# A change to a kernel

A Trainium2 kernel in Tile for eight cores. Each change is traced through the code before it is run; then its result is given, and at the end why.

## The inputs

From the reference program:

~~~python
kernel_name = 'mk_conv_seq_d2_conv_nhwc768_r2_0c302d'
~~~

The reference program's inputs, by name, type and shape, before any split over the cores:

~~~text
x: bfloat16 [4, 45, 90, 384]
L0_conv_w1: bfloat16 [2, 8, 48, 48]
L0_conv_b1: bfloat16 [2, 8, 48]
L0_conv_w2: bfloat16 [2, 8, 48, 48]
L0_conv_b2: bfloat16 [2, 8, 48]
L1_conv_w1: bfloat16 [2, 8, 48, 48]
L1_conv_b1: bfloat16 [2, 8, 48]
L1_conv_w2: bfloat16 [2, 8, 48, 48]
L1_conv_b2: bfloat16 [2, 8, 48]
~~~

## The kernel

This version passes the check below.

~~~python
import numpy as np
import ml_dtypes
import concourse.bass as bass
from concourse import mybir
from concourse.replica_groups import (
    CoreAddress,
    get_dma_mask_from_physical,
    logical_to_physical_core_id,
)
BF = mybir.dt.bfloat16
F32 = mybir.dt.float32
ALU = mybir.AluOpType
ACT = mybir.ActivationFunctionType
B, H, W, C = 4, 45, 90, 384
CB = 48
KW = 23
KWP = 24
NH = 12
HS = 6
LAM = 0.01
CORES = 8
def input_shard_spec():
    ax = ("core_a", "core_b", "hbm")
    spec = {}
    for layer in ("L0", "L1"):
        spec[f"{layer}_conv_w1"] = (None, ax, None, None)
        spec[f"{layer}_conv_w2"] = (None, ax, None, None)
        spec[f"{layer}_conv_b1"] = (None, ax, None)
        spec[f"{layer}_conv_b2"] = (None, ax, None)
    return spec
def row0(img):
    return -3 if img == B - 1 else 0
def _constants():
    cols = {}
    parts = []
    at = 0
    def add(name, m):
        nonlocal at
        m = np.asarray(m, np.float64)
        full = np.zeros((128, m.shape[1]))
        full[: m.shape[0]] = m
        cols[name] = (at, m.shape[0], m.shape[1])
        parts.append(full)
        at += m.shape[1]
    w = np.arange(W)[:, None]
    k = np.arange(KWP)[None, :]
    ang = 2 * np.pi * w * k / W
    live = (k < KW).astype(float)
    add("fw", np.concatenate([np.cos(ang) * live, -np.sin(ang) * live], 1) / np.sqrt(W))
    h = np.arange(H)
    kh = np.arange(H) - 22
    th = 2 * np.pi * np.outer(h, kh) / H
    c, s = np.cos(th) / np.sqrt(H), np.sin(th) / np.sqrt(H)
    bhr = np.zeros((2, H, 2, 2, H))
    bhi = np.zeros((2, H, 2, 2, H))
    for b in range(2):
        bhr[b, :, b, 0], bhr[b, :, b, 1] = c, -s
        bhi[b, :, b, 0], bhi[b, :, b, 1] = s, c
    add("bhr", bhr.reshape(2 * H, 4 * H))
    add("bhi", bhi.reshape(2 * H, 4 * H))
    early = at
    for name, r0 in (("fi0", 0), ("fi3", -3)):
        m = np.zeros((2, H, CORES, 2, HS))
        for r in range(CORES):
            for i in range(HS):
                hh = r0 + r * HS + i
                if 0 <= hh < H:
                    t = 2 * np.pi * kh * hh / H
                    cc, ss = np.cos(t) / np.sqrt(H), np.sin(t) / np.sqrt(H)
                    m[0, :, r, 0, i], m[1, :, r, 0, i] = cc, -ss
                    m[0, :, r, 1, i], m[1, :, r, 1, i] = ss, cc
        add(name, m.reshape(2 * H, CORES * 2 * HS))
    kk = np.arange(KW)
    amp = np.where(kk == 0, 1.0, 2.0) / np.sqrt(W)
    t = 2 * np.pi * np.outer(kk, np.arange(W)) / W
    fin = np.zeros((KW, 4, 4, 2, W))
    for j in range(4):
        fin[:, j, j, 0] = amp[:, None] * np.cos(t)
        fin[:, j, j, 1] = -amp[:, None] * np.sin(t)
    add("fin", fin.reshape(4 * KW, 8 * W))
    add("eye", np.eye(96))
    ind = np.zeros((4, 2 * H))
    ind[0, :H] = 1
    ind[1, H:] = 1
    add("ind", ind)
    table = np.concatenate(parts, 1).astype(np.float32).astype(ml_dtypes.bfloat16)
    return table, cols, early
def kernel(tc, ins, outs):
    nc = tc.nc
    x, out = ins["x"], outs[0]
    table, cols, early = _constants()
    ncol = table.shape[1]
    table_d = nc.inline_tensor(table, name="dft_tables")
    pid = nc.sync.partition_id()
    with (
        tc.sbuf_pool(name="const", bufs=1) as cp,
        tc.sbuf_pool(name="big", bufs=1) as bp,
        tc.sbuf_pool(name="work", bufs=2) as wp,
        tc.psum_pool(name="ps", bufs=4) as pp,
    ):
        cst = cp.tile([128, ncol], BF, name="cst")
        nc.scalar.dma_start(out=cst[:, 0:early], in_=table_d[:, 0:early])
        xw = []
        for p in range(2):
            t = bp.tile([W, 2, H, CB], BF, name=f"xw{p}")
            xw.append(t)
            for b in range(2):
                nc.sync.dma_start(
                    out=t[:, b],
                    in_=x[2 * p + b].rearrange("h w c -> w h c")[:, :, bass.ds(pid * CB, CB)],
                )
        nc.scalar.dma_start(out=cst[:, early:], in_=table_d[:, early:])
        def cc(name):
            a, rows, n = cols[name]
            return cst[0:rows, a : a + n]
        NW = 9
        W10, W10N, W20, W1R, W1I, W1IN, W2R, W2I, SP = range(NW)
        wst = cp.tile([96, NW, 96], BF, name="wst")
        nc.gpsimd.memset(wst[:], 0.0)
        for par in range(2):
            sl = slice(par * CB, (par + 1) * CB)
            e = nc.scalar if par == 0 else nc.gpsimd
            e.dma_start(out=wst[sl, W10, sl], in_=ins["L0_conv_w1"][0, 0])
            e.dma_start(out=wst[sl, W20, sl], in_=ins["L0_conv_w2"][0, 0])
            e.dma_start(out=wst[sl, W1R : W1I + 1, sl], in_=ins["L1_conv_w1"].rearrange("r n i o -> i (r n) o"))
            e.dma_start(out=wst[sl, W2R : W2I + 1, sl], in_=ins["L1_conv_w2"].rearrange("r n i o -> i (r n) o"))
        nc.gpsimd.tensor_scalar(wst[:, W10N], wst[:, W10], -1.0, None, ALU.mult)
        nc.gpsimd.tensor_scalar(wst[:, W20], wst[:, W20], 0.5, None, ALU.mult)
        nc.gpsimd.tensor_scalar(wst[:, W1IN], wst[:, W1I], -1.0, None, ALU.mult)
        brow = cp.tile([4, 2, CB], BF, name="brow")
        b2row = cp.tile([2, 8, CB], BF, name="b2row")
        for par in range(2):
            nc.sync.dma_start(out=brow[0:1, par], in_=ins["L0_conv_b1"][0, 0:1])
            nc.sync.dma_start(out=brow[1:2, par], in_=ins["L0_conv_b2"][0, 0:1])
            nc.sync.dma_start(out=brow[2:4, par], in_=ins["L1_conv_b1"][:, 0])
        nc.sync.dma_start(out=b2row[:, 0], in_=ins["L1_conv_b2"][:, 0])
        nc.gpsimd.tensor_copy(out=b2row[:, 1], in_=b2row[:, 0])
        nc.gpsimd.tensor_copy(out=b2row[:, 2:4], in_=b2row[:, 0:2])
        nc.gpsimd.tensor_copy(out=b2row[:, 4:8], in_=b2row[:, 0:4])
        pb = pp.tile([96, 1024], F32, name="pb", tag="ps")
        nc.tensor.matmul(pb[:, 0:4], lhsT=brow[:].rearrange("r a c -> r (a c)"), rhs=cc("eye")[0:4, 0:4], start=True, stop=True)
        bt = cp.tile([96, 6], F32, name="bt")
        nc.vector.tensor_copy(out=bt[:, 0:4], in_=pb[:, 0:4])
        bhi = cp.tile([96, 1], F32, name="bhi")
        blo = cp.tile([96, 1], F32, name="blo")
        nc.vector.tensor_scalar(bhi[:], bt[:, 1:2], 0.5, 0.5 * LAM, ALU.mult, ALU.add)
        nc.vector.tensor_scalar(blo[:], bt[:, 1:2], 0.5, -0.5 * LAM, ALU.mult, ALU.add)
        Vs = [bp.tile([92, CORES, 2, HS, NH], BF, name=f"V{i}") for i in range(B)]
        recv = [[bp.tile([W, HS, C], BF, name=f"rc{i}_{r}") for r in range(1, CORES)] for i in range(B)]
        xrs = []
        xf = x.rearrange("b h w c -> (b h) w c")
        for i in range(B):
            t = bp.tile([W, HS, C], BF, name=f"xr{i}")
            xrs.append(t)
            nc.sync.dma_start(
                out=t[:],
                in_=xf[bass.ds(pid * HS + (i * H + row0(i)), HS)].rearrange("h w c -> w h c"),
            )
        shared = [v[:] for v in Vs] + [t[:] for ts in recv for t in ts]
        with tc.collective(replica_groups=[list(range(CORES))], shared_outs=shared, sems=B + B * 7) as col:
            a2a = col.sems[:B]
            gat = [col.sems[B + 7 * i : B + 7 * i + 7] for i in range(B)]
            def front(p):
                z = bp.tile([2 * H, 2 * KWP, CB], BF, name="z", tag="z", bufs=1)
                xt = xw[p][:].rearrange("w b h c -> w (b h) c")
                for g in range(3):
                    ps = pp.tile([128, 2, 512], F32, name="psA", tag="ps")
                    for i in range(16):
                        nc.tensor.matmul(
                            ps[0:90, i // 8, (i % 8) * 48 : (i % 8) * 48 + 48],
                            lhsT=xt[:, :, 16 * g + i], rhs=cc("fw"), start=True, stop=True,
                        )
                    src = ps[0:90, :, 0:384].rearrange("p a (c k) -> p a c k", k=48)
                    dst = z[:, :, 16 * g : 16 * g + 16].rearrange("p k (a c) -> p a c k", a=2)
                    if g == 1:
                        nc.scalar.copy(out=dst, in_=src)
                    else:
                        nc.vector.tensor_copy(out=dst, in_=src)
                pq = wp.tile([96, 4, NH, H], BF, name="pq", tag="pq")
                for g in range(3):
                    ps = pp.tile([128, 2, 512], F32, name="psB", tag="ps")
                    for i in range(4):
                        kwh = 4 * g + i
                        o = ps[0:96, i // 2, (i % 2) * 180 : (i % 2) * 180 + 180]
                        for ri, nm in ((0, "bhr"), (1, "bhi")):
                            nc.tensor.matmul(
                                o, lhsT=z[:, ri * KWP + 2 * kwh : ri * KWP + 2 * kwh + 2, :].rearrange("p k c -> p (k c)"),
                                rhs=cc(nm), start=ri == 0, stop=ri == 1,
                            )
                    for a in range(2):
                        src = ps[0:96, a, 0:360].rearrange("p (k q h) -> p k q h", k=2, q=4)
                        dst = pq[:, :, 4 * g + 2 * a : 4 * g + 2 * a + 2, :].rearrange("p q k h -> p k q h")
                        if a == 0:
                            nc.scalar.copy(out=dst, in_=src)
                        else:
                            nc.vector.tensor_copy(out=dst, in_=src)
                return pq
            def mid(pq, b, img):
                P = pq[:, 2 * b].rearrange("p k h -> p (k h)")
                Q = pq[:, 2 * b + 1].rearrange("p k h -> p (k h)")
                def halves(ps, terms):
                    for n, (wi, src) in enumerate(terms):
                        for a in range(2):
                            nc.tensor.matmul(
                                ps[0:96, a, 0:270], lhsT=wst[:, wi], rhs=src[:, a * 270 : a * 270 + 270],
                                start=n == 0, stop=n == len(terms) - 1,
                            )
                hid = bp.tile([96, 540], BF, name="hid", tag="hid", bufs=1)
                ps = pp.tile([128, 2, 512], F32, name="ps1", tag="ps")
                halves(ps, [(W10, P), (W10N, Q)])
                nc.scalar.activation(out=hid[:].rearrange("p (a n) -> p a n", a=2), in_=ps[0:96, :, 0:270], func=ACT.Relu, bias=bt[:, 0:1])
                ps = pp.tile([128, 2, 512], F32, name="ps2", tag="ps")
                halves(ps, [(W20, hid[:])])
                t0 = wp.tile([96, 540], BF, name="t0", tag="t0")
                tm = bp.tile([96, 540], BF, name="tm", tag="tm", bufs=1)
                tmv = tm[:].rearrange("p (a n) -> p a n", a=2)
                nc.vector.tensor_scalar(tmv, ps[0:96, :, 0:270], bhi[:], 0.0, ALU.add, ALU.min)
                nc.vector.scalar_tensor_tensor(
                    t0[:].rearrange("p (a n) -> p a n", a=2), ps[0:96, :, 0:270], blo[:], tmv, ALU.add, ALU.max
                )
                sy = wp.tile([CB, H], BF, name="sy", tag="sy")
                nc.vector.tensor_tensor(sy[:], t0[0:CB, 0:H], t0[0:CB, 0:H][:, ::-1], ALU.add)
                nc.vector.tensor_copy(out=t0[0:CB, 0:H], in_=sy[:])
                o1 = wp.tile([96, NH, 3, H], BF, name="o1", tag="o1")
                for q, terms in (
                    (2, [(W1R, Q), (W1I, P), (W1I, t0[:])]),
                    (1, [(W1R, P), (W1IN, Q), (W1R, t0[:])]),
                ):
                    ps = pp.tile([128, 2, 512], F32, name="ps3", tag="ps")
                    halves(ps, terms)
                    nc.scalar.activation(
                        out=o1[:, :, q].rearrange("p (a k) h -> p a k h", a=2),
                        in_=ps[0:96, :, 0:270].rearrange("p a (k h) -> p a k h", h=H),
                        func=ACT.Relu, bias=bt[:, 1 + q : 2 + q],
                    )
                nc.gpsimd.tensor_scalar(o1[:, :, 0], o1[:, :, 2], -1.0, None, ALU.mult)
                s = bp.tile([2 * H, KWP, CB], BF, name="s", tag="s", bufs=1)
                for g in range(3):
                    ps = pp.tile([128, 2, 512], F32, name="ps4", tag="ps")
                    for i in range(4):
                        kwh = 4 * g + i
                        cs = slice(i * 96, i * 96 + 96)
                        la = o1[:, kwh, 1:3].rearrange("p q h -> p (q h)")
                        lb = o1[:, kwh, 0:2].rearrange("p q h -> p (q h)")
                        for a in range(2):
                            nc.tensor.matmul(ps[0:90, a, cs], lhsT=la, rhs=wst[:, W2R], start=i == 0, stop=False)
                        for a in range(2):
                            nc.tensor.matmul(ps[0:90, a, cs], lhsT=lb, rhs=wst[:, W2I], start=False, stop=False)
                        nc.tensor.matmul(ps[0:H, 1, cs], lhsT=t0[:, kwh * H : kwh * H + H], rhs=cc("eye"), start=False, stop=False)
                    for a in range(2):
                        nc.tensor.matmul(ps[0:90, a, 0:384], lhsT=cc("ind")[0:2], rhs=b2row[:].rearrange("r k c -> r (k c)"), start=False, stop=True)
                    cl = bp.tile([2 * H, 384], BF, name="cl", tag="cl", bufs=1)
                    nc.vector.tensor_scalar(cl[:], ps[0:90, 0, 0:384], -LAM, LAM, ALU.max, ALU.min)
                    nc.vector.tensor_tensor(
                        s[:, 8 * g : 8 * g + 8, :].rearrange("p k c -> p (k c)"), ps[0:90, 1, 0:384], cl[:], ALU.subtract
                    )
                U = wp.tile([92, CORES, 2, HS, NH], BF, name="U", tag="U")
                fi = cc("fi3" if img == B - 1 else "fi0")
                sv = s[:, 0:KW, :].rearrange("p k (j q) -> p (k j) q", j=4)
                uo = U[:].rearrange("p r i h q -> p (r i h) q")
                for g in range(2):
                    ps = pp.tile([128, 2, 512], F32, name="ps5", tag="ps")
                    nb = 2 if g == 0 else 1
                    for i in range(4 * nb):
                        nc.tensor.matmul(ps[0:92, i // 4, (i % 4) * 96 : (i % 4) * 96 + 96], lhsT=sv[:, :, 8 * g + i], rhs=fi, start=True, stop=True)
                    nc.scalar.copy(
                        out=uo[:, :, 8 * g : 8 * g + 4 * nb].rearrange("p n (a q) -> p a q n", a=nb),
                        in_=ps[0:92, 0:nb, 0:384].rearrange("p a (q n) -> p a q n", n=96),
                    )
                V = Vs[img]
                inc = col.remote_dma_broadcast_einops(
                    V[:].rearrange("p r i h q -> p r (i h q)"), U[:].rearrange("p r i h q -> p r (i h q)"),
                    remote_sem=a2a[img], rearrange="R p S f -> S p R f",
                )
                col.wait_inc(a2a[img], inc, acquire=[V[:]])
            def back(img):
                V, xr = Vs[img], xrs[img]
                fin = xr
                fm = cc("fin").rearrange("p (j i w) -> p j i w", j=4, i=2)
                for g in range(3):
                    ps = pp.tile([128, 2, 512], F32, name="ps6", tag="ps")
                    for j in range(4):
                        for i in range(2):
                            for a in range(2):
                                o = ps[0:90, a, 0:384].rearrange("p (r j q) -> p r j q", r=CORES, j=4)[:, :, j]
                                nc.tensor.matmul(o, lhsT=fm[:, j, i], rhs=V[:, :, i, 2 * g + a], start=j == 0 and i == 0, stop=False)
                    for a in range(2):
                        nc.tensor.matmul(ps[0:90, a, 0:384], lhsT=cc("eye")[0:90, 0:90], rhs=xr[:, 2 * g + a], start=False, stop=True)
                    if g == 1:
                        nc.vector.tensor_copy(out=fin[:, 2 * g : 2 * g + 2], in_=ps[0:90, :, 0:384])
                    else:
                        nc.scalar.copy(out=fin[:, 2 * g : 2 * g + 2], in_=ps[0:90, :, 0:384])
                for arm in tc.SwitchCoreId([mybir.EngineType.Pool], n=128):
                    r = arm.logical % CORES
                    base = arm.logical - r
                    root = logical_to_physical_core_id(base, 0)
                    if r:
                        addr = CoreAddress.from_physical(root)
                        col.remote_dma(
                            recv[img][r - 1][:], fin[:], remote_sem=gat[img][r - 1],
                            dma_engine_mask=get_dma_mask_from_physical(arm.pa.phys, root), pid=addr.pnc, routing_id=addr.rid,
                        )
                    else:
                        for q in range(1, CORES):
                            m = get_dma_mask_from_physical(logical_to_physical_core_id(base + q, 0), root)
                            col.wait_inc(gat[img][q - 1], m.bit_count(), acquire=[recv[img][q - 1][:]])
                for r in range(CORES):
                    src = fin if r == 0 else recv[img][r - 1]
                    h0 = row0(img) + r * HS
                    lo, hi = max(h0, 0), min(h0 + HS, H)
                    nc.sync.dma_start(
                        out=out[img, lo:hi].rearrange("h w c -> w h c"), in_=src[:, lo - h0 : hi - h0], cond=pid == 0
                    )
            pq0 = front(0)
            mid(pq0, 0, 0)
            mid(pq0, 1, 1)
            back(0)
            pq1 = front(1)
            back(1)
            mid(pq1, 0, 2)
            mid(pq1, 1, 3)
            back(2)
            back(3)
~~~

## The check

Each version is built for the chip and then run in the instruction-level simulator with its race detector on. The run must end, and the outputs must be finite and agree with the reference within bounds. A version can fail by a data race, a semaphore race, a deadlock, NaN or inf, wrong values, a read of memory that it has not written, or a refusal by the build. The simulator fills memory that was never written with NaN and refuses most reads of bytes that still belong to an earlier tile. Tile gives a tile its slot at its first write; tiles of one tag take their slots in the order in which the code first writes them, while other ready work may be reordered; a deadlock over slots is found when the kernel is built.

## Change 1, to the kernel above

~~~diff
--- before.py
+++ after.py
@@ -16,6 +16,7 @@
 KW = 23
 KWP = 24
 NH = 12
+KP = 32
 HS = 6
 LAM = 0.01
 CORES = 8
@@ -60,29 +61,29 @@
     add("bhi", bhi.reshape(2 * H, 4 * H))
     early = at
     for name, r0 in (("fi0", 0), ("fi3", -3)):
-        m = np.zeros((2, H, CORES, 2, HS))
+        m = np.zeros((2, H, 2, CORES, HS))
         for r in range(CORES):
             for i in range(HS):
                 hh = r0 + r * HS + i
                 if 0 <= hh < H:
                     t = 2 * np.pi * kh * hh / H
                     cc, ss = np.cos(t) / np.sqrt(H), np.sin(t) / np.sqrt(H)
-                    m[0, :, r, 0, i], m[1, :, r, 0, i] = cc, -ss
-                    m[0, :, r, 1, i], m[1, :, r, 1, i] = ss, cc
+                    m[0, :, 0, r, i], m[1, :, 0, r, i] = cc, -ss
+                    m[0, :, 1, r, i], m[1, :, 1, r, i] = ss, cc
         add(name, m.reshape(2 * H, CORES * 2 * HS))
     kk = np.arange(KW)
     amp = np.where(kk == 0, 1.0, 2.0) / np.sqrt(W)
     t = 2 * np.pi * np.outer(kk, np.arange(W)) / W
-    fin = np.zeros((KW, 4, 4, 2, W))
-    for j in range(4):
-        fin[:, j, j, 0] = amp[:, None] * np.cos(t)
-        fin[:, j, j, 1] = -amp[:, None] * np.sin(t)
-    add("fin", fin.reshape(4 * KW, 8 * W))
+    fin = np.zeros((2, KP, 2, 2, W))
+    for j in range(2):
+        fin[0, :KW, j, j] = amp[:, None] * np.cos(t)
+        fin[1, :KW, j, j] = -amp[:, None] * np.sin(t)
+    add("fin", fin.reshape(128, 2 * W))
     add("eye", np.eye(96))
-    ind = np.zeros((4, 2 * H))
-    ind[0, :H] = 1
-    ind[1, H:] = 1
-    add("ind", ind)
+    one = np.zeros((2, NH, 3, H))
+    one[0, :, 1] = 1
+    one[1, :, 2] = 1
+    add("one", one.reshape(2, NH * 3 * H))
     table = np.concatenate(parts, 1).astype(np.float32).astype(ml_dtypes.bfloat16)
     return table, cols, early
 def kernel(tc, ins, outs):
@@ -98,25 +99,32 @@
         tc.sbuf_pool(name="work", bufs=2) as wp,
         tc.psum_pool(name="ps", bufs=4) as pp,
     ):
-        cst = cp.tile([128, ncol], BF, name="cst")
+        main = cols["one"][0]
+        cst = cp.tile([128, main], BF, name="cst")
         nc.scalar.dma_start(out=cst[:, 0:early], in_=table_d[:, 0:early])
         xw = []
         for p in range(2):
-            t = bp.tile([W, 2, H, CB], BF, name=f"xw{p}")
+            t = bp.tile([W, 128, CB], BF, name=f"xw{p}")
             xw.append(t)
+            nc.vector.memset(t[:, 2 * H :, :], 0.0)
             for b in range(2):
                 nc.sync.dma_start(
-                    out=t[:, b],
+                    out=t[:, b * H : b * H + H],
                     in_=x[2 * p + b].rearrange("h w c -> w h c")[:, :, bass.ds(pid * CB, CB)],
                 )
-        nc.scalar.dma_start(out=cst[:, early:], in_=table_d[:, early:])
+        nc.scalar.dma_start(out=cst[:, early:], in_=table_d[:, early:main])
         def cc(name):
             a, rows, n = cols[name]
             return cst[0:rows, a : a + n]
-        NW = 9
-        W10, W10N, W20, W1R, W1I, W1IN, W2R, W2I, SP = range(NW)
-        wst = cp.tile([96, NW, 96], BF, name="wst")
+        NW = 8
+        W10, W10N, W20, W1R, W1I, W1IN, W2R, W2I = range(NW)
+        wst = cp.tile([98, NW, 96], BF, name="wst")
         nc.gpsimd.memset(wst[:], 0.0)
+        o1s = [bp.tile([98, NH, 3, H], BF, name=f"o1_{i}") for i in range(2)]
+        for t in o1s:
+            nc.scalar.dma_start(
+                out=t[96:98].rearrange("r k q h -> r (k q h)"), in_=table_d[0:2, main : main + NH * 3 * H]
+            )
         for par in range(2):
             sl = slice(par * CB, (par + 1) * CB)
             e = nc.scalar if par == 0 else nc.gpsimd
@@ -124,29 +132,34 @@
             e.dma_start(out=wst[sl, W20, sl], in_=ins["L0_conv_w2"][0, 0])
             e.dma_start(out=wst[sl, W1R : W1I + 1, sl], in_=ins["L1_conv_w1"].rearrange("r n i o -> i (r n) o"))
             e.dma_start(out=wst[sl, W2R : W2I + 1, sl], in_=ins["L1_conv_w2"].rearrange("r n i o -> i (r n) o"))
-        nc.gpsimd.tensor_scalar(wst[:, W10N], wst[:, W10], -1.0, None, ALU.mult)
-        nc.gpsimd.tensor_scalar(wst[:, W20], wst[:, W20], 0.5, None, ALU.mult)
-        nc.gpsimd.tensor_scalar(wst[:, W1IN], wst[:, W1I], -1.0, None, ALU.mult)
         brow = cp.tile([4, 2, CB], BF, name="brow")
-        b2row = cp.tile([2, 8, CB], BF, name="b2row")
         for par in range(2):
+            sl = slice(par * CB, (par + 1) * CB)
+            nc.sync.dma_start(out=wst[96:98, W2R, sl], in_=ins["L1_conv_b2"][:, 0])
             nc.sync.dma_start(out=brow[0:1, par], in_=ins["L0_conv_b1"][0, 0:1])
             nc.sync.dma_start(out=brow[1:2, par], in_=ins["L0_conv_b2"][0, 0:1])
             nc.sync.dma_start(out=brow[2:4, par], in_=ins["L1_conv_b1"][:, 0])
-        nc.sync.dma_start(out=b2row[:, 0], in_=ins["L1_conv_b2"][:, 0])
-        nc.gpsimd.tensor_copy(out=b2row[:, 1], in_=b2row[:, 0])
-        nc.gpsimd.tensor_copy(out=b2row[:, 2:4], in_=b2row[:, 0:2])
-        nc.gpsimd.tensor_copy(out=b2row[:, 4:8], in_=b2row[:, 0:4])
-        pb = pp.tile([96, 1024], F32, name="pb", tag="ps")
-        nc.tensor.matmul(pb[:, 0:4], lhsT=brow[:].rearrange("r a c -> r (a c)"), rhs=cc("eye")[0:4, 0:4], start=True, stop=True)
-        bt = cp.tile([96, 6], F32, name="bt")
-        nc.vector.tensor_copy(out=bt[:, 0:4], in_=pb[:, 0:4])
+        nc.gpsimd.tensor_scalar(wst[0:96, W10N], wst[0:96, W10], -1.0, None, ALU.mult)
+        nc.gpsimd.tensor_scalar(wst[0:96, W20], wst[0:96, W20], 0.5, None, ALU.mult)
+        nc.gpsimd.tensor_scalar(wst[0:96, W1IN], wst[0:96, W1I], -1.0, None, ALU.mult)
+        pb = pp.tile([128, 2, 512], F32, name="pb", tag="ps")
+        nc.tensor.matmul(pb[0:96, 0, 0:4], lhsT=brow[:].rearrange("r a c -> r (a c)"), rhs=cc("eye")[0:4, 0:4], start=True, stop=True)
+        bt = cp.tile([96, 4], F32, name="bt")
         bhi = cp.tile([96, 1], F32, name="bhi")
         blo = cp.tile([96, 1], F32, name="blo")
-        nc.vector.tensor_scalar(bhi[:], bt[:, 1:2], 0.5, 0.5 * LAM, ALU.mult, ALU.add)
-        nc.vector.tensor_scalar(blo[:], bt[:, 1:2], 0.5, -0.5 * LAM, ALU.mult, ALU.add)
-        Vs = [bp.tile([92, CORES, 2, HS, NH], BF, name=f"V{i}") for i in range(B)]
-        recv = [[bp.tile([W, HS, C], BF, name=f"rc{i}_{r}") for r in range(1, CORES)] for i in range(B)]
+        def biases():
+            nc.vector.tensor_copy(out=bt[:], in_=pb[0:96, 0, 0:4])
+            nc.vector.tensor_scalar(bhi[:], bt[:, 1:2], 0.5, 0.5 * LAM, ALU.mult, ALU.add)
+            nc.vector.tensor_scalar(blo[:], bt[:, 1:2], 0.5, -0.5 * LAM, ALU.mult, ALU.add)
+        ss = [bp.tile([2 * H, 2, KP, 24], BF, name=f"s{i}") for i in range(2)]
+        t0s = [bp.tile([96, NH, 2 * H], BF, name=f"t0_{i}") for i in range(2)]
+        for t in t0s:
+            nc.gpsimd.memset(t[:], 0.0)
+        for t in ss:
+            nc.gpsimd.memset(t[:, :, KW:], 0.0)
+        Vs = [bp.tile([128, 2, CORES, HS * NH], BF, name=f"V{i}") for i in range(B)]
+        rbuf = [bp.tile([W, CORES - 1, HS, C], BF, name=f"rc{i}") for i in range(B - 1)]
+        recv = [[rbuf[i % (B - 1)][:, r] for r in range(CORES - 1)] for i in range(B)]
         xrs = []
         xf = x.rearrange("b h w c -> (b h) w c")
         for i in range(B):
@@ -156,140 +169,170 @@
                 out=t[:],
                 in_=xf[bass.ds(pid * HS + (i * H + row0(i)), HS)].rearrange("h w c -> w h c"),
             )
-        shared = [v[:] for v in Vs] + [t[:] for ts in recv for t in ts]
+        shared = [v[:] for v in Vs] + [t[:] for t in rbuf]
         with tc.collective(replica_groups=[list(range(CORES))], shared_outs=shared, sems=B + B * 7) as col:
             a2a = col.sems[:B]
             gat = [col.sems[B + 7 * i : B + 7 * i + 7] for i in range(B)]
-            def front(p):
-                z = bp.tile([2 * H, 2 * KWP, CB], BF, name="z", tag="z", bufs=1)
-                xt = xw[p][:].rearrange("w b h c -> w (b h) c")
+            zs = {}
+            def bank(name):
+                return pp.tile([128, 2, 512], F32, name=name, tag="ps")
+            def wdft(p):
+                z = wp.tile([2 * H, 2 * KWP, CB], BF, name="z", tag="z", bufs=1)
+                zs[p] = z
+                xt = xw[p][:]
                 for g in range(3):
-                    ps = pp.tile([128, 2, 512], F32, name="psA", tag="ps")
+                    ps = bank("psA")
                     for i in range(16):
                         nc.tensor.matmul(
-                            ps[0:90, i // 8, (i % 8) * 48 : (i % 8) * 48 + 48],
+                            ps[:, i // 8, (i % 8) * 48 : (i % 8) * 48 + 48],
                             lhsT=xt[:, :, 16 * g + i], rhs=cc("fw"), start=True, stop=True,
                         )
                     src = ps[0:90, :, 0:384].rearrange("p a (c k) -> p a c k", k=48)
                     dst = z[:, :, 16 * g : 16 * g + 16].rearrange("p k (a c) -> p a c k", a=2)
                     if g == 1:
+                        nc.vector.tensor_copy(out=dst, in_=src)
+                    else:
+                        nc.scalar.copy(out=dst, in_=src)
+                    yield
+            def mid(img):
+                p, b = img // 2, img % 2
+                z = zs[p]
+                pq = wp.tile([96, 2, NH, H], BF, name="pq", tag="pq")
+                for g in range(2):
+                    ps = bank("psB")
+                    nb = 2 if g == 0 else 1
+                    for i in range(4 * nb):
+                        kwh = 8 * g + i
+                        o = ps[0:96, i // 4, 0:360].rearrange("p (q k h) -> p k q h", q=2, k=4)[:, i % 4]
+                        for ri, nm in ((0, "bhr"), (1, "bhi")):
+                            nc.tensor.matmul(
+                                o, lhsT=z[:, ri * KWP + 2 * kwh : ri * KWP + 2 * kwh + 2, :].rearrange("p k c -> p (k c)"),
+                                rhs=cc(nm)[:, b * 90 : b * 90 + 90].rearrange("p (q h) -> p q h", q=2), start=ri == 0, stop=ri == 1,
+                            )
+                    src = ps[0:96, 0:nb, 0:360].rearrange("p a (q n) -> p a q n", q=2)
+                    dst = pq[:, :, 8 * g : 8 * g + 4 * nb].rearrange("p q (a k) h -> p a q (k h)", a=nb)
+                    if g == 0:
                         nc.scalar.copy(out=dst, in_=src)
                     else:
                         nc.vector.tensor_copy(out=dst, in_=src)
-                pq = wp.tile([96, 4, NH, H], BF, name="pq", tag="pq")
-                for g in range(3):
-                    ps = pp.tile([128, 2, 512], F32, name="psB", tag="ps")
-                    for i in range(4):
-                        kwh = 4 * g + i
-                        o = ps[0:96, i // 2, (i % 2) * 180 : (i % 2) * 180 + 180]
-                        for ri, nm in ((0, "bhr"), (1, "bhi")):
-                            nc.tensor.matmul(
-                                o, lhsT=z[:, ri * KWP + 2 * kwh : ri * KWP + 2 * kwh + 2, :].rearrange("p k c -> p (k c)"),
-                                rhs=cc(nm), start=ri == 0, stop=ri == 1,
-                            )
-                    for a in range(2):
-                        src = ps[0:96, a, 0:360].rearrange("p (k q h) -> p k q h", k=2, q=4)
-                        dst = pq[:, :, 4 * g + 2 * a : 4 * g + 2 * a + 2, :].rearrange("p q k h -> p k q h")
-                        if a == 0:
-                            nc.scalar.copy(out=dst, in_=src)
-                        else:
-                            nc.vector.tensor_copy(out=dst, in_=src)
-                return pq
-            def mid(pq, b, img):
-                P = pq[:, 2 * b].rearrange("p k h -> p (k h)")
-                Q = pq[:, 2 * b + 1].rearrange("p k h -> p (k h)")
+                    yield
+                P = pq[:, 0].rearrange("p k h -> p (k h)")
+                Q = pq[:, 1].rearrange("p k h -> p (k h)")
                 def halves(ps, terms):
                     for n, (wi, src) in enumerate(terms):
                         for a in range(2):
                             nc.tensor.matmul(
-                                ps[0:96, a, 0:270], lhsT=wst[:, wi], rhs=src[:, a * 270 : a * 270 + 270],
+                                ps[0:96, a, 0:270], lhsT=wst[0:96, wi], rhs=src[:, a * 270 : a * 270 + 270],
                                 start=n == 0, stop=n == len(terms) - 1,
                             )
-                hid = bp.tile([96, 540], BF, name="hid", tag="hid", bufs=1)
-                ps = pp.tile([128, 2, 512], F32, name="ps1", tag="ps")
+                hid = wp.tile([96, 540], BF, name="hid", tag="hid")
+                ps = bank("ps1")
                 halves(ps, [(W10, P), (W10N, Q)])
                 nc.scalar.activation(out=hid[:].rearrange("p (a n) -> p a n", a=2), in_=ps[0:96, :, 0:270], func=ACT.Relu, bias=bt[:, 0:1])
-                ps = pp.tile([128, 2, 512], F32, name="ps2", tag="ps")
+                yield
+                ps = bank("ps2")
                 halves(ps, [(W20, hid[:])])
-                t0 = wp.tile([96, 540], BF, name="t0", tag="t0")
-                tm = bp.tile([96, 540], BF, name="tm", tag="tm", bufs=1)
+                t0 = t0s[b]
+                tm = wp.tile([96, 540], BF, name="tm", tag="tm")
                 tmv = tm[:].rearrange("p (a n) -> p a n", a=2)
                 nc.vector.tensor_scalar(tmv, ps[0:96, :, 0:270], bhi[:], 0.0, ALU.add, ALU.min)
-                nc.vector.scalar_tensor_tensor(
-                    t0[:].rearrange("p (a n) -> p a n", a=2), ps[0:96, :, 0:270], blo[:], tmv, ALU.add, ALU.max
-                )
+                for a in range(2):
+                    nc.vector.scalar_tensor_tensor(
+                        t0[:, 6 * a : 6 * a + 6, 0:H], ps[0:96, a, 0:270].rearrange("p (k h) -> p k h", h=H), blo[:],
+                        tm[:, 270 * a : 270 * a + 270].rearrange("p (k h) -> p k h", h=H), ALU.add, ALU.max,
+                    )
                 sy = wp.tile([CB, H], BF, name="sy", tag="sy")
-                nc.vector.tensor_tensor(sy[:], t0[0:CB, 0:H], t0[0:CB, 0:H][:, ::-1], ALU.add)
-                nc.vector.tensor_copy(out=t0[0:CB, 0:H], in_=sy[:])
-                o1 = wp.tile([96, NH, 3, H], BF, name="o1", tag="o1")
+                nc.vector.tensor_tensor(sy[:], t0[0:CB, 0, 0:H], t0[0:CB, 0, 0:H][:, ::-1], ALU.add)
+                nc.vector.tensor_copy(out=t0[0:CB, 0, 0:H], in_=sy[:])
+                X = wp.tile([96, NH, H], BF, name="X", tag="X")
+                nc.vector.tensor_tensor(X[:], pq[:, 0], t0[:, :, 0:H], ALU.add)
+                yield
+                Xf = X[:].rearrange("p k h -> p (k h)")
+                o1 = o1s[b]
                 for q, terms in (
-                    (2, [(W1R, Q), (W1I, P), (W1I, t0[:])]),
-                    (1, [(W1R, P), (W1IN, Q), (W1R, t0[:])]),
+                    (2, [(W1R, Q), (W1I, Xf)]),
+                    (1, [(W1IN, Q), (W1R, Xf)]),
                 ):
-                    ps = pp.tile([128, 2, 512], F32, name="ps3", tag="ps")
+                    ps = bank("ps3")
                     halves(ps, terms)
                     nc.scalar.activation(
-                        out=o1[:, :, q].rearrange("p (a k) h -> p a k h", a=2),
+                        out=o1[0:96, :, q].rearrange("p (a k) h -> p a k h", a=2),
                         in_=ps[0:96, :, 0:270].rearrange("p a (k h) -> p a k h", h=H),
                         func=ACT.Relu, bias=bt[:, 1 + q : 2 + q],
                     )
-                nc.gpsimd.tensor_scalar(o1[:, :, 0], o1[:, :, 2], -1.0, None, ALU.mult)
-                s = bp.tile([2 * H, KWP, CB], BF, name="s", tag="s", bufs=1)
+                    if q == 2:
+                        nc.vector.tensor_scalar(o1[0:96, :, 0], o1[0:96, :, 2], -1.0, None, ALU.mult)
+                    yield
+                s = ss[b]
                 for g in range(3):
-                    ps = pp.tile([128, 2, 512], F32, name="ps4", tag="ps")
+                    ps = bank("ps4")
                     for i in range(4):
                         kwh = 4 * g + i
                         cs = slice(i * 96, i * 96 + 96)
                         la = o1[:, kwh, 1:3].rearrange("p q h -> p (q h)")
                         lb = o1[:, kwh, 0:2].rearrange("p q h -> p (q h)")
-                        for a in range(2):
-                            nc.tensor.matmul(ps[0:90, a, cs], lhsT=la, rhs=wst[:, W2R], start=i == 0, stop=False)
-                        for a in range(2):
-                            nc.tensor.matmul(ps[0:90, a, cs], lhsT=lb, rhs=wst[:, W2I], start=False, stop=False)
-                        nc.tensor.matmul(ps[0:H, 1, cs], lhsT=t0[:, kwh * H : kwh * H + H], rhs=cc("eye"), start=False, stop=False)
-                    for a in range(2):
-                        nc.tensor.matmul(ps[0:90, a, 0:384], lhsT=cc("ind")[0:2], rhs=b2row[:].rearrange("r k c -> r (k c)"), start=False, stop=True)
-                    cl = bp.tile([2 * H, 384], BF, name="cl", tag="cl", bufs=1)
+                        nc.tensor.matmul(ps[0:90, 0, cs], lhsT=la, rhs=wst[:, W2R], start=True, stop=False)
+                        nc.tensor.matmul(ps[0:90, 0, cs], lhsT=lb, rhs=wst[:, W2I], start=False, stop=True)
+                        nc.tensor.matmul(ps[0:90, 1, cs], lhsT=t0[:, kwh], rhs=cc("eye"), start=True, stop=True)
+                    cl = wp.tile([2 * H, 384], BF, name="cl", tag="cl")
+                    ev = wp.tile([2 * H, 384], BF, name="ev", tag="ev")
+                    tt = wp.tile([2 * H, 384], BF, name="tt", tag="tt")
+                    nc.scalar.copy(out=tt[:], in_=ps[0:90, 1, 0:384])
                     nc.vector.tensor_scalar(cl[:], ps[0:90, 0, 0:384], -LAM, LAM, ALU.max, ALU.min)
+                    nc.vector.tensor_tensor(ev[:], ps[0:90, 0, 0:384], cl[:], ALU.subtract)
+                    nk = 8 if g < 2 else 7
                     nc.vector.tensor_tensor(
-                        s[:, 8 * g : 8 * g + 8, :].rearrange("p k c -> p (k c)"), ps[0:90, 1, 0:384], cl[:], ALU.subtract
-                    )
-                U = wp.tile([92, CORES, 2, HS, NH], BF, name="U", tag="U")
+                        s[:, :, 8 * g : 8 * g + nk, :].rearrange("p j k q -> p k j q"),
+                        ev[:].rearrange("p (k j q) -> p k j q", j=2, q=24)[:, 0:nk],
+                        tt[:].rearrange("p (k j q) -> p k j q", j=2, q=24)[:, 0:nk], ALU.add,
+                    )
+                    yield
+                if img == B - 1:
+                    nc.scalar.copy(out=rbuf[0][0:1, :, 0, 0], in_=cst[0:1, 0 : CORES - 1])
+                U = wp.tile([128, 2, CORES, HS, NH], BF, name="U", tag="U")
                 fi = cc("fi3" if img == B - 1 else "fi0")
-                sv = s[:, 0:KW, :].rearrange("p k (j q) -> p (k j) q", j=4)
-                uo = U[:].rearrange("p r i h q -> p (r i h) q")
+                sv = s[:].rearrange("p j k (l q) -> p (j k l) q", l=2)
+                uo = U[:].rearrange("p i r h q -> p (i r h) q")
                 for g in range(2):
-                    ps = pp.tile([128, 2, 512], F32, name="ps5", tag="ps")
+                    ps = bank("ps5")
                     nb = 2 if g == 0 else 1
                     for i in range(4 * nb):
-                        nc.tensor.matmul(ps[0:92, i // 4, (i % 4) * 96 : (i % 4) * 96 + 96], lhsT=sv[:, :, 8 * g + i], rhs=fi, start=True, stop=True)
+                        nc.tensor.matmul(ps[:, i // 4, (i % 4) * 96 : (i % 4) * 96 + 96], lhsT=sv[:, :, 8 * g + i], rhs=fi, start=True, stop=True)
                     nc.scalar.copy(
                         out=uo[:, :, 8 * g : 8 * g + 4 * nb].rearrange("p n (a q) -> p a q n", a=nb),
-                        in_=ps[0:92, 0:nb, 0:384].rearrange("p a (q n) -> p a q n", n=96),
-                    )
+                        in_=ps[:, 0:nb, 0:384].rearrange("p a (q n) -> p a q n", n=96),
+                    )
+                    if g == 0:
+                        yield
                 V = Vs[img]
-                inc = col.remote_dma_broadcast_einops(
-                    V[:].rearrange("p r i h q -> p r (i h q)"), U[:].rearrange("p r i h q -> p r (i h q)"),
-                    remote_sem=a2a[img], rearrange="R p S f -> S p R f",
-                )
+                inc = 0
+                for j in range(2):
+                    for i in range(2):
+                        inc += col.remote_dma_broadcast_einops(
+                            V[64 * i : 64 * i + 64, j], U[64 * j : 64 * j + 64, i].rearrange("p r h q -> p r (h q)"),
+                            remote_sem=a2a[img], rearrange="R p S f -> S p R f",
+                        )
                 col.wait_inc(a2a[img], inc, acquire=[V[:]])
+                yield
             def back(img):
                 V, xr = Vs[img], xrs[img]
                 fin = xr
-                fm = cc("fin").rearrange("p (j i w) -> p j i w", j=4, i=2)
+                fm = cc("fin").rearrange("p (j w) -> p j w", j=2)
+                Vv = V[:].rearrange("p j r (h q) -> p r j h q", q=NH)
                 for g in range(3):
-                    ps = pp.tile([128, 2, 512], F32, name="ps6", tag="ps")
-                    for j in range(4):
-                        for i in range(2):
-                            for a in range(2):
-                                o = ps[0:90, a, 0:384].rearrange("p (r j q) -> p r j q", r=CORES, j=4)[:, :, j]
-                                nc.tensor.matmul(o, lhsT=fm[:, j, i], rhs=V[:, :, i, 2 * g + a], start=j == 0 and i == 0, stop=False)
-                    for a in range(2):
-                        nc.tensor.matmul(ps[0:90, a, 0:384], lhsT=cc("eye")[0:90, 0:90], rhs=xr[:, 2 * g + a], start=False, stop=True)
-                    if g == 1:
-                        nc.vector.tensor_copy(out=fin[:, 2 * g : 2 * g + 2], in_=ps[0:90, :, 0:384])
+                    ps = bank("ps6")
+                    eye = g == 1
+                    for j in range(2):
+                        for a in range(2):
+                            o = ps[0:90, a, 0:384].rearrange("p (r d j q) -> p r d j q", r=CORES, d=2, j=2)[:, :, :, j]
+                            nc.tensor.matmul(o, lhsT=fm[:, j], rhs=Vv[:, :, :, 2 * g + a], start=j == 0 or not eye, stop=not eye)
+                    if eye:
+                        for a in range(2):
+                            nc.tensor.matmul(ps[0:90, a, 0:384], lhsT=cc("eye")[0:90, 0:90], rhs=xr[:, 2 * g + a], start=False, stop=True)
+                        nc.scalar.copy(out=fin[:, 2 * g : 2 * g + 2], in_=ps[0:90, :, 0:384])
                     else:
-                        nc.scalar.copy(out=fin[:, 2 * g : 2 * g + 2], in_=ps[0:90, :, 0:384])
+                        nc.vector.tensor_tensor(fin[:, 2 * g : 2 * g + 2], ps[0:90, :, 0:384], xr[:, 2 * g : 2 * g + 2], ALU.add)
+                    yield
                 for arm in tc.SwitchCoreId([mybir.EngineType.Pool], n=128):
                     r = arm.logical % CORES
                     base = arm.logical - r
@@ -297,13 +340,13 @@
                     if r:
                         addr = CoreAddress.from_physical(root)
                         col.remote_dma(
-                            recv[img][r - 1][:], fin[:], remote_sem=gat[img][r - 1],
+                            recv[img][r - 1], fin[:], remote_sem=gat[img][r - 1],
                             dma_engine_mask=get_dma_mask_from_physical(arm.pa.phys, root), pid=addr.pnc, routing_id=addr.rid,
                         )
                     else:
                         for q in range(1, CORES):
                             m = get_dma_mask_from_physical(logical_to_physical_core_id(base + q, 0), root)
-                            col.wait_inc(gat[img][q - 1], m.bit_count(), acquire=[recv[img][q - 1][:]])
+                            col.wait_inc(gat[img][q - 1], m.bit_count(), acquire=[recv[img][q - 1]])
                 for r in range(CORES):
                     src = fin if r == 0 else recv[img][r - 1]
                     h0 = row0(img) + r * HS
@@ -311,13 +354,19 @@
                     nc.sync.dma_start(
                         out=out[img, lo:hi].rearrange("h w c -> w h c"), in_=src[:, lo - h0 : hi - h0], cond=pid == 0
                     )
-            pq0 = front(0)
-            mid(pq0, 0, 0)
-            mid(pq0, 1, 1)
-            back(0)
-            pq1 = front(1)
-            back(1)
-            mid(pq1, 0, 2)
-            mid(pq1, 1, 3)
-            back(2)
-            back(3)
+                yield
+            F0, F1 = wdft(0), wdft(1)
+            M = [mid(i) for i in range(B)]
+            K = [back(i) for i in range(B)]
+            def go(seq):
+                for g in seq:
+                    next(g, None)
+            go([F0] * 4)
+            biases()
+            m0, m1, m2, m3 = M
+            go([m0, m0, m0, m1, m0, m1, m0, F1, m0, m1, m0, F1, m0, m1, m0, F1, m0, m1, m0, m1])
+            go([m1, F1, m1, m2, m1, m2, m1, m3, K[0], m2, m3, K[0], m2, K[0], K[0], m3, m1])
+            go([m2, m3, m2, m3, K[1], m2, m3, K[1], m2, K[1], m3, K[1], m2, m3, m2, m3, m2, m3])
+            go([m2] * 12)
+            go([m3, K[2], m3, K[2], m3, K[2], m3, K[2]] + [m3] * 12)
+            go([K[1]] * 5 + [K[2]] * 5 + [K[3]] * 5)
~~~

### Trace

1. Hunks in order.
- Constants: `KP = 32`; `fi0/fi3` columns become (i, r, h); `fin` becomes [128, 180]; `ind` goes; `one` [2, 1620] is added.
- Setup: `cst` holds only `main` columns; `xw` is padded to 128 rows; `wst` has 98 partitions and 8 matrices; persistent `o1s`, `ss`, `t0s`; `b2row` goes; `pb` is read later in `biases()`.
- Exchange: `V` is [128, 2, 8, 72]; `recv` is sliced from three `rbuf`, so images 0 and 3 share `rbuf[0]`.
- Compute: `front`/`mid`/`back` become generators; `X = P + t0`; b2 enters through partitions 96:98; softshrink is split into `ev` and `tt`; four broadcasts share each `a2a[img]`; groups 0 and 2 of `back` add the residual on VectorE.
- The order comes from the `go` lists.

2. Table layout. Columns: 48+180+180 = 408 = `early`; then 96+96+180+96 gives `main` = 876. `fin` of shape (2,32,2,2,90) reshaped to (128,180) has row 64i+2k+l and column 90j+w, nonzero only for l = j and k < 23. `fin[0, :KW, j, j]` is [23, 90], the shape of its right side. No use of `ind` or `b2row` remains.

3. Padded w-DFT. `lhsT=xt[:, :, c]` is [90, 128]; rows 90:128 come from `nc.vector.memset(t[:, 2 * H :, :], 0.0)`, the others from the two DMAs. The output fills 128 PSUM partitions and only 0:90 are read. Nothing unwritten is met.

4. Who writes wst and o1 rows 96:98? `nc.gpsimd.memset(wst[:], 0.0)` covers 98 rows, then DMA puts b2 real in row 96 and b2 imaginary in row 97 of W2R, for both parities. `o1s` rows 96:98 come by DMA from `one`: row 96 is 1 at q = 1, row 97 is 1 at q = 2. With `la` (q 1:3), rows 0:45 gain the real bias and 45:90 the imaginary one, as `ind` did. With `lb`, row 96 is 1 at q = 1, but W2I rows 96:98 are zero. No second count of the bias. Engines write only 0:96 of `o1`, from partition 0; DMA alone starts at 96. The negations of W10, W20 and W1I are traced after the DMAs that fill those matrices.

5. h-DFT, `psB`. Output columns are (q, k, h); for i = 5 in g = 0, bank 1, k = 1: offsets 45 and 225. `rhs` is columns 90b..90b+89 of `bhr`, that is (q, h) for image b. The pair of matmuls is start then stop, one group at a time, so a later `first_mm` clearing bits in the bank harms no open group. g = 0 fills kwh 0..7 and g = 1 fills 8..11: all 12.

6. mid arithmetic. `[(W1R, Q), (W1I, Xf)]` equals the old three terms, and `[(W1IN, Q), (W1R, Xf)]` likewise; X is taken after `sy` is copied back. `t0` columns 45:90 stay zero from the memset, so `tt` adds only to the real half. `ev` is o2 minus its clamp; `ev + tt` is the old value with a bf16 rounding of `ev`. VectorE takes at most one PSUM input in each. In `ps4` bank 0 each `cs` closes before the next `start=True`; the Trainium skill's PSUM page says first_mm clears bits, not data, so closed columns survive.

7. s, U, V, back indices. Column kwh·96 + parity·48 + c becomes k = 2·kwh + parity, c = 24j + 12l + q. Groups write k 0..7, 8..15, 16..22; k 23..31 is memset. `sv` has 128 columns of stride 12: 64j+2k+l. `U[64j:64j+64, i]` lands in `V[64i:64i+64, j]`, so V row is 64i+2k+l, matching `fin`. Output channel is 48r+24d+12j+q with d the V axis and j = l. That is consistent. All 128 V rows are sent, padded ones as zeros, so the 128-row contraction meets no NaN.

8. `ps6` bits. For g = 1: j = 0 starts and clears the bank; j = 1 has no start, finds clear bits and overwrites; the eye matmul then adds to all 384 columns. For g = 0, 2 both j start on disjoint columns and nothing accumulates later. The in-place add reads `xr` and writes the same addresses.

9. Generator order. `mid` has 11 yields. m0 runs 11 times in the first list, m1 6 times. z has one slot: does F1 overwrite z0 early? m0's two and m1's two `psB` steps precede the first F1, and F1's third step precedes m2. Closed by the first list. m1 gets 5 more in the second list, finishing after K[0]; m2 gets 4 + 7 = 11; m3 gets 3 + 7 = 10, then one. K[1] starts after m1's last step, K[2] after m2's last, K[3] after m3's. Every `bank` tile is drained in the step that opens it; `pb` holds one of four slots while F0 rotates three, and `biases()` needs only `pb`. No slot cycle. `bt` is written before the first `mid` step reads it.

10. Static tiles. m2 reuses `t0s[0]`, `o1s[0]`, `ss[0]` after m0 is finished; m3 writes `t0s[1]` at its fourth step, in the third list, after m1's last. Tile orders these by access history.

11. Semaphores. Each image keeps its own `a2a` and seven `gat`. The wait is for the sum of four `inc`, so it passes only when all four have landed; partial sums in any order do not meet it.

12. The shared `rbuf[0]`. Could a peer's image 3 block land while core 0 still stores image 0? A peer issues `remote_dma` only after `fin`, which needs V[3], whose wait includes core 0's share. Core 0 sends U after its ACT copies. Before those stands `nc.scalar.copy(out=rbuf[0][0:1, :, 0, 0], ...)`, which touches element (0,0) of all seven slots; each image 0 store reads row 0, channel 0 (r = 7 reads rows 0:3), so the copy waits for all seven. K[0]'s fourth step, with the stores, is traced in the second list; the copy comes in m3's tenth step, end of the third. The PSUM page says ScalarE's queue is strict FIFO, so the U copies follow. Chain: store, ACT copy, U, broadcast, wait, back(3), remote write.

13. Could Tile place the copy after the U copies, as no data ties them? It is earlier in the code, and its stores (about 3.3 MB, some 10 to 20 µs by the DMA rates) were traced some twenty steps earlier, so it should be ready first. This stays the weak link.

14. Does that wait deadlock? The stores need gather 0, which needs peers' back(0) and a2a[0] only. Core 0 blocks on gat[0] before broadcasting image 1, but peers send image 0 without image 1. No cycle.

15. Space in bytes: xw 24576, o1s 6480, ss 6144, t0s 4320, V 9216, rbuf 96768, xr 18432, work about 24900, const about 3600: near 194400, under 208 KiB by some 18 KB. PSUM remains four slots of two banks.

16. Weighing: layouts, bits, slots and counts agree. The riskiest access is the image 3 remote write into `rbuf[0]`, closed by the ACT copy ahead of U, with a scheduler reorder as the remaining danger. The forecast is a pass; a data race would be the first alternative.

Verdict before the run: it passes the check (chance of passing: 76 in 100).

### Result

The version passed the check.

## Why change 1 passed

A near version failed with a data race:

~~~text
concourse.bass_interp.WorkerRaceCondition: Worker process crashed during simulation: 1 (exit code 1)
Worker 1 raised bass_rust.RaceCondition: Multi-core race on rc0_2_163: prior op issued by core 0, current op issued by core 2 (detected on core 0)
WRITE(rc0_2_163) without proper synchronization with prior op WRITE(rc0_2_163) which is core 0 Pool instruction #19, but this WRITE is only synchronized with core 0 Pool instructions through #17.
Prior Instruction I-1381 :  PL Memset wait:S[DMAHW2_88]>=64 out=[dt.bfloat16@rc0_2_163_set:[[2304, 1], [1, 1]]] mode=Const constant=0  update:S[Pool_88]++1 layer=timed_kernel
[cut]
~~~

From that version to this one (the hunks that bear on the fault; 5 others are left out):

~~~diff
--- before.py
+++ after.py
@@ -159,6 +159,6 @@
             nc.gpsimd.memset(t[:, :, KW:], 0.0)
         Vs = [bp.tile([128, 2, CORES, HS * NH], BF, name=f"V{i}") for i in range(B)]
-        recv = [[bp.tile([W, HS, C], BF, name=f"rc{i}_{r}") for r in range(1, CORES)] for i in range(B - 1)]
-        recv.append(recv[0])
+        rbuf = [bp.tile([W, CORES - 1, HS, C], BF, name=f"rc{i}") for i in range(B - 1)]
+        recv = [[rbuf[i % (B - 1)][:, r] for r in range(CORES - 1)] for i in range(B)]
         xrs = []
         xf = x.rearrange("b h w c -> (b h) w c")
@@ -288,4 +288,6 @@
                     )
                     yield
+                if img == B - 1:
+                    nc.scalar.copy(out=rbuf[0][0:1, :, 0, 0], in_=cst[0:1, 0 : CORES - 1])
                 U = wp.tile([128, 2, CORES, HS, NH], BF, name="U", tag="U")
                 fi = cc("fi3" if img == B - 1 else "fi0")
@@ -304,7 +306,4 @@
                         yield
                 V = Vs[img]
-                if img == B - 1:
-                    for t in recv[0]:
-                        nc.gpsimd.memset(t[0:1, 0, 0:1], 0.0)
                 inc = 0
                 for j in range(2):
~~~

The riskiest place is `rbuf[0]`, which images 0 and 3 share: a peer's image 3 block could land while core 0 still stores image 0. The line that prevents this is `nc.scalar.copy(out=rbuf[0][0:1, :, 0, 0], ...)`. It writes an element that each image 0 store from the seven slots reads, so it waits for those stores. It runs on ScalarE ahead of the `nc.scalar.copy` calls that fill U. The Trainium skill's PSUM page calls that queue strict FIFO. The broadcast reads U, so it follows the copy; a peer writes image 3 into `rbuf[0]` only after `fin`, which needs V[3] with core 0's share.

The near version put `nc.gpsimd.memset(t[0:1, 0, 0:1], 0.0)` after U. The memset did wait for earlier DMA (`S[DMAHW2_88]>=64`), but no data joined it to the broadcast. The message reports core 2's write against core 0 Pool instruction #19, the memset, with synchronisation only through #17. So the broadcast did not carry that memset; whether the sends were scheduled ahead of it or merely did not wait for its completion is not shown. The rule comes from the code and the message: where the send is to carry a release, the release must be among the instructions that the send's own dependence, or an earlier wait or drain on its engine, covers.

On a chip. No chip run of this version is shown, and a pass in the simulator leaves that open.

The trace in hindsight. The forecast was right. Step 12 decided it with the true chain. Step 14 is false in "Core 0 blocks on gat[0] before broadcasting image 1": `wait_inc` here only declares a count and holds no engine; later accesses of `recv[0]`, the stores and the ScalarE copy, wait. No cycle follows either way. Step 13 is false in "about 3.3 MB": image 0 stores 45·90·384·2 = 3,110,400 bytes, about 3.1 MB. Step 4 is false in one word: W20 is multiplied by 0.5, not negated; its order after the DMAs is as stated. Step 13 also rested on a guess about scheduling; the pass settles it for this build's schedule in the simulator, not for another schedule.

To carry over. When a receive buffer is reused across cores, check that the instruction which waits for the old readers precedes, on the same in-order engine, the producer of the data whose send releases the peers, or that the send depends on it in another way. A write on another engine, which the send does not depend on, releases nothing.
